# A change to a kernel

A Trainium2 kernel in Tile. Each change is traced through the code before it is run; then its result is given, and at the end why.

## The inputs

From the reference program:

~~~python
kernel_name = 'mk_conv_preact_d2_conv_nchw8_5b6c1f'
def setup_inputs(seed: int = 0):
    np.random.seed(seed)
    _w = jnp.asarray
    def _rec_inputs():
        import jax
        import jax.numpy as jnp
        _gk = jax.random.key(seed)
        x = 0.4999 + 0.2886 * jax.random.normal(jax.random.fold_in(_gk, 1), (32, 8, 256, 256), jnp.float32)
        return x
    x = _rec_inputs()
    def _L0_conv_setup():
        import jax, jax.numpy as jnp
        import numpy as np
        B, C_IN, C_OUT, HID, H, W = (32, 8, 8, 128, 256, 256)
        R, EPS, BETA, STEPS = (3.9, 0.3, 0.15, 15)
        GATE_HID = 8
        def _conv(x, w, b=None, groups=1):
            kh, kw = (w.shape[-2], w.shape[-1])
            y = jax.lax.conv_general_dilated(x, w, window_strides=(1, 1), padding=[(kh // 2, kh // 2), (kw // 2, kw // 2)], dimension_numbers=('NCHW', 'OIHW', 'NCHW'), feature_group_count=groups)
            if b is not None:
                y = y + b[None, :, None, None]
            return y
        key = jax.random.key(seed)
        ks = jax.random.split(key, 10)
        x = jax.random.uniform(ks[0], (B, C_IN, H, W), dtype=jnp.float32)
        K_raw = jnp.abs(jax.random.uniform(ks[1], (C_OUT, 1, 3, 3), dtype=jnp.float32))
        K_local = K_raw / K_raw.sum(axis=(-1, -2), keepdims=True)
        s = 0.05
        Wp = jax.random.normal(ks[2], (HID, C_IN, 3, 3), dtype=jnp.float32) * s
        bp = jax.random.normal(ks[3], (HID,), dtype=jnp.float32) * s
        Wu = jax.random.normal(ks[4], (C_OUT, HID, 1, 1), dtype=jnp.float32) * s
        bu = jax.random.normal(ks[5], (C_OUT,), dtype=jnp.float32) * s
        gate_in = C_IN + 2 * C_OUT
        Wg1 = jax.random.normal(ks[6], (GATE_HID, gate_in, 3, 3), dtype=jnp.float32) * s
        bg1 = jax.random.normal(ks[7], (GATE_HID,), dtype=jnp.float32) * s
        Wg2 = jax.random.normal(ks[8], (C_OUT, GATE_HID, 1, 1), dtype=jnp.float32) * s
        bg2 = jax.random.normal(ks[9], (C_OUT,), dtype=jnp.float32) * s
        return dict(x=x, K_local=K_local, Wp=Wp, bp=bp, Wu=Wu, bu=bu, Wg1=Wg1, bg1=bg1, Wg2=Wg2, bg2=bg2)
    _L0_conv_all = _L0_conv_setup()
    _L0_conv_in = {k: v for k, v in _L0_conv_all.items() if k in ('K_local', 'Wp', 'bp', 'Wu', 'bu', 'Wg1', 'bg1', 'Wg2', 'bg2', )}
    del _L0_conv_all
    def _L1_conv_setup():
        import jax
        import jax.numpy as jnp
        from jax import lax
        import numpy as np
        MAX_Q = 127.0
        def _quantize(v, scale):
            return jnp.clip(jnp.round(v * scale), -MAX_Q, MAX_Q)
        key = jax.random.key(seed)
        kx, kw, kb = jax.random.split(key, 3)
        x = jax.random.normal(kx, (32, 8, 384, 384), dtype=jnp.float32)
        weight = jax.random.normal(kw, (8, 8, 3, 3), dtype=jnp.float32) * 0.1
        bias = jax.random.normal(kb, (8,), dtype=jnp.float32) * 0.01
        return {'x': x, 'weight': weight, 'bias': bias}
    _L1_conv_all = _L1_conv_setup()
    _L1_conv_in = {k: v for k, v in _L1_conv_all.items() if k in ('weight', 'bias', )}
    del _L1_conv_all
    return {
        "x": x,
        "L0_conv_K_local": _L0_conv_in["K_local"],
        "L0_conv_Wp": _L0_conv_in["Wp"],
        "L0_conv_bp": _L0_conv_in["bp"],
        "L0_conv_Wu": _L0_conv_in["Wu"],
        "L0_conv_bu": _L0_conv_in["bu"],
        "L0_conv_Wg1": _L0_conv_in["Wg1"],
        "L0_conv_bg1": _L0_conv_in["bg1"],
        "L0_conv_Wg2": _L0_conv_in["Wg2"],
        "L0_conv_bg2": _L0_conv_in["bg2"],
        "L1_conv_weight": _L1_conv_in["weight"],
        "L1_conv_bias": _L1_conv_in["bias"],
    }
~~~

## The kernel

This version passes the check below. Parts that the changes do not touch are left out, as marked.

~~~python
from contextlib import ExitStack
import numpy as np
import concourse.bass as bass
import concourse.tile as tile
from concourse import mybir
from concourse._compat import with_exitstack
F32 = mybir.dt.float32
BF16 = mybir.dt.bfloat16
F32R = mybir.dt.float32r
AF = mybir.ActivationFunctionType
ALU = mybir.AluOpType
AX = mybir.AxisListType
DRAM = bass.MemoryType.DRAM
PSUM = bass.MemoryType.PSUM
P = 128
C = 8
H = W = 256
HID = 128
R_CML, EPS_CML, BETA, STEPS = 3.9, 0.3, 0.15, 15
GN_EPS = 1e-5
MAX_Q = 127.0
ROUND = 1.5 * 2.0**23
NB = 19
STEP = 14
PW = W + 2
PROWS = 268
ROW = 2 * C * PW
R4 = 32
NT = 9
TSTEP = 28
NJ = W // 4
GB = 4
NBUF = 3 * GB
FLOOR = -1.0e12
K_M, K_A, K_B, K_MASK, K_JUNK, K_GRP = 0, 384, 512, 640, 644, 646
K_COLS = 650
# ... lines 37 to 57 left out
def _patches(kl):
    q, r = np.arange(P) // R4, 2 * (np.arange(P) % 16) + np.arange(P) // 16 % 2
    dq, ky = q[:, None] - q[None, :], r[:, None] - r[None, :] + 1
    upper = (q >= 2)[:, None] & np.ones((P, P), bool)
    kxs = [dq + 2, dq, np.where(upper, dq - 2, dq + 4)]
    out, centre = np.zeros((P, kl.shape[0], 3, P), np.float32), np.zeros((P, 3, P), np.float32)
    for i, kx in enumerate(kxs):
        ok = (kx >= 0) & (kx <= 2) & (ky >= 0) & (ky <= 2)
        for c in range(kl.shape[0]):
            out[:, c, i, :] = np.where(ok, kl[c][ky.clip(0, 2), kx.clip(0, 2)], 0.0)
        centre[:, i, :] = (kx == 1) & (ky == 1)
    return out, centre
# ... lines 70 to 85 left out
):
    nc = tc.nc
    B = x.shape[0]
    V, S, G, T = nc.vector, nc.scalar, nc.gpsimd, nc.tensor
    def dram_ap(t, offset, dims):
        return bass.AP(t.tensor, t.offset + offset, dims)
    cp = ctx.enter_context(tc.tile_pool(name="const", bufs=1))
    dp = ctx.enter_context(tc.tile_pool(name="scratch", bufs=1, space=DRAM))
    masks = cp.tile([P, 4], F32, name="masks")
    sel_a = cp.tile([P, P], F32, name="sel_a")
    sel_b = cp.tile([P, P], F32, name="sel_b")
    avg = cp.tile([P, P], F32, name="avg")
    mhalf = cp.tile([P, 4], F32, name="mhalf")
    lw = cp.tile([P, C, 3, P], F32, name="lw")
    junk = cp.tile([P, 2], F32, name="junk")
    grp = cp.tile([P, 4], F32, name="grp")
    mean_x = cp.tile([P, B, 4], F32, name="mean_x")
    rstd_x = cp.tile([P, B, 4], F32, name="rstd_x")
    gw = cp.tile([P, 9, P], F32, name="gw")
    gw2 = cp.tile([P, P], F32, name="gw2")
    qw = cp.tile([P, 3, P], BF16, name="qw")
    wp_hi = cp.tile([P, 3, HID], F32R, name="wp_hi")
    wp_lo = cp.tile([P, 3, HID], F32R, name="wp_lo")
    wu_z = cp.tile([HID, 56], F32, name="wu_z")
    bp_sb = cp.tile([P, 1], F32, name="bp_sb")
    bv = cp.tile([P, 4], F32, name="bv")
    sw = cp.tile([P, 1], F32, name="sw")
    mean_y = cp.tile([P, B], F32, name="mean_y")
    rstd_y = cp.tile([P, B], F32, name="rstd_y")
    dev_y = cp.tile([P, B], F32, name="dev_y")
    zt = cp.tile([P, 64], F32, name="zt")
    xp_s = [dp.tile([PROWS, 2, C, PW], F32, name=f"xp_s{i}") for i in range(NBUF)]
    xq_s = [dp.tile([C, H, 4, NJ], F32, name=f"xq_s{i}") for i in range(NBUF)]
    cm_s = [dp.tile([PROWS, C, W], F32, name=f"cm_s{i}") for i in range(NBUF)]
    nc_s = [dp.tile([PROWS, C, W], F32, name=f"nc_s{i}") for i in range(NBUF)]
    y_s = [dp.tile([PROWS, C, W], F32, name=f"y_s{b}") for b in range(B)]
    with tc.tile_pool(name="prep", bufs=1) as pp, tc.tile_pool(name="prep2", bufs=2) as pp2:
        kt = pp.tile([P, K_COLS], F32, name="kt")
        nc.sync.dma_start(kt, konst)
        nc.sync.dma_start(lw, kloc)
        kc = pp.tile([P, 3, P], F32, name="kc")
        nc.sync.dma_start(kc, kcen)
        g1 = pp.tile([P, 216], F32, name="g1")
        nc.sync.dma_start(g1, wg1)
        g2 = pp.tile([P, C], F32, name="g2")
        nc.sync.dma_start(g2, wg2)
        wl = pp.tile([P, 72], F32, name="wl")
        nc.sync.dma_start(wl, w1)
        wp32 = pp.tile([P, 3, HID], F32, name="wp32")
# ... lines 135 to 146 left out
        ):
            k = 64 if w == W else 43
            for row, m in ((0, 1), (257, 5), (262, 5), (267, 1)):
                borders.append(
                    (
                        dram_ap(t, row * n * w, [[w, m * n], [k, w // k], [1, k]]),
                        zt[: m * n, :k].unsqueeze(1).to_broadcast([m * n, w // k, k]),
                    )
                )
        for _ in range(4 * GB):
            nc.scalar.dma_start(*borders.pop(0))
        V.tensor_copy(masks, kt[:, K_MASK : K_MASK + 4])
        V.tensor_copy(junk, kt[:, K_JUNK : K_JUNK + 2])
        V.tensor_copy(grp, kt[:, K_GRP : K_GRP + 4])
        V.tensor_copy(sel_a, kt[:, K_A : K_A + P])
# ... lines 162 to 164 left out
        lin = -R_CML * (1.0 - BETA)
        V.tensor_scalar(kc, kc, lin * (1.0 - EPS_CML), None, ALU.mult)
        for c in range(C):
            V.scalar_tensor_tensor(lw[:, c], lw[:, c], lin * EPS_CML, kc, ALU.mult, ALU.add)
        def blocks(dst, src, off):
            for dy in range(3):
                t = kt[:, K_M + dy * P : K_M + (dy + 1) * P].rearrange("p (r o) -> p r o", o=C)
                w = src[:, off(dy) : off(dy) + C].unsqueeze(1).to_broadcast([P, 16, C])
                if dy == 0:
                    V.tensor_tensor(dst.rearrange("p (r o) -> p r o", o=C), t, w, ALU.mult)
                else:
                    tmp = pp2.tile([P, P], F32, name="tmp", tag="tmp")
                    V.tensor_tensor(tmp.rearrange("p (r o) -> p r o", o=C), t, w, ALU.mult)
                    V.tensor_tensor(dst, dst, tmp, ALU.add)
        for s in range(3):
            for dx in range(3):
                blocks(gw[:, s * 3 + dx, :], g1, lambda dy: ((s * 3 + dy) * 3 + dx) * C)
        V.tensor_tensor(
            gw2.rearrange("p (r o) -> p r o", o=C),
            kt[:, K_M + P : K_M + 2 * P].rearrange("p (r o) -> p r o", o=C),
            g2.unsqueeze(1).to_broadcast([P, 16, C]),
            ALU.mult,
        )
        wmax = pp.tile([P, 1], F32, name="wmax")
        V.tensor_reduce(wmax, wl, AX.X, ALU.max, apply_absolute_value=True)
        wall = pp.tile([P, 1], F32, name="wall")
        G.partition_all_reduce(wall, wmax, P, bass.bass_isa.ReduceOp.max)
        V.reciprocal(sw, wall)
        V.tensor_scalar(sw, sw, MAX_Q, None, ALU.mult)
        V.tensor_scalar(wl, wl, sw, None, ALU.mult)
        V.tensor_scalar(wl, wl, ROUND, ROUND, ALU.add, ALU.subtract)
        V.tensor_scalar(wl, wl, MAX_Q, -MAX_Q, ALU.min, ALU.max)
        for dx in range(3):
            t32 = pp2.tile([P, P], F32, name="t32", tag="t32")
            blocks(t32, wl, lambda dy: (dy * 3 + dx) * C)
            V.tensor_copy(qw[:, dx, :], t32)
    with ExitStack() as one:
        one.enter_context(tc.manual_schedule(engines={mybir.EngineType.PE}))
        pool = lambda name, bufs, **kw: one.enter_context(
            tc.tile_pool(name=name, bufs=bufs, reuse_waits="tile", **kw)
        )
        hp, xp, sp2, gp, bp2 = pool("hp", 12), pool("xp", 4), pool("sp2", 1), pool("gp", 3), pool("bp2", 2)
        st, imp, wk, wk1, np_ = pool("st", 2), pool("imp", 3), pool("wk", 2), pool("wk1", 2), pool("np", 1)
        ps_c, ps_a = pool("ps_c", 6, space=PSUM), pool("ps_a", 2, space=PSUM)
        fixed = lambda shape, name, dt=F32: np_.tile(shape, dt, name=name)
        hi, lo = fixed([P, 2, 2, PW], "hi", F32R), fixed([P, 2, 2, PW], "lo", F32R)
        xnbs = [fixed([P, 2, PW], f"xnb{i}") for i in range(2)]
        cmbs = [fixed([P, 2, PW], f"cmb{i}") for i in range(3)]
        nbs = [fixed([P, 2, PW], f"nb{i}") for i in range(3)]
        for t in (hi, lo):
            for w in (0, PW - 1):
                G.memset(t[:, :, :, w].bitcast(F32), 0.0)
        for t in (*xnbs, *cmbs, *nbs):
            for w in (0, PW - 1):
                G.memset(t[:, :, w], 0.0)
        TU = 2 * NT
        m_a = [fixed([P, TU, NJ + 2], f"m_a{i}") for i in range(2)]
        m_b = [fixed([P, TU, NJ + 1], f"m_b{i}") for i in range(2)]
        d_a = [fixed([P, TU, NJ], f"d_a{i}") for i in range(4)]
        d_b = [fixed([P, TU, NJ + 1], f"d_b{i}") for i in range(4)]
        for t in m_a:
            G.memset(t[:, :, 0], 0.0)
            G.memset(t[:, :, NJ + 1], 0.0)
        for t in d_b:
            G.memset(t[:, :, 0], 0.0)
            G.memset(t[:, :, NJ], 0.0)
        def normalise(jobs):
            def begin(b, gs):
                xrs = []
                for g in gs:
                    xr = xp.tile([P, 2, 2, W], F32, name="xr", tag="xr")
                    nc.sync.dma_start(
                        xr.rearrange("p c h w -> p (c h) w"),
                        dram_ap(x, (b * C + 2 * g) * H * W, [[W, P], [P * W, 4], [1, W]]),
                    )
                    xrs.append(xr)
                return b, gs, xrs
            def take(b, gs, xrs):
                mv = st.tile([P, 2, 2], F32, name="mv", tag="mv")
                stats = st.tile([P, 2, 2, 6], F32, name="stats", tag="stats")
                for i, xr in enumerate(xrs):
                    for j in range(2):
                        V.bn_stats(stats[:, i, j, :], xr[:, j].rearrange("p h w -> p (h w)"))
                    V.bn_aggr(mv[:, i, :], stats[:, i].rearrange("p j s -> p (j s)"))
                return b, gs, xrs, mv
            def scale(b, gs, xrs, mv):
                n = len(gs)
                m = mean_x[:, b, gs[0] : gs[0] + n]
                pm = ps_c.tile([P, 512], F32, name="pm", tag="pt")
                T.matmul(pm[:, 0:n], avg, mv[:, :n, 0], start=True, stop=True)
                V.tensor_copy(m, pm[:, 0:n])
                e = st.tile([P, 2], F32, name="e", tag="e")[:, :n]
                V.tensor_tensor(e, mv[:, :n, 0], m, ALU.subtract)
                V.tensor_tensor(e, e, e, ALU.mult)
                V.tensor_tensor(e, e, mv[:, :n, 1], ALU.add)
                return e
            def stores(b, g, xq):
                for h in range(2):
# ... lines 263 to 266 left out
                for h in range(2):
                    for j, src in enumerate((hi, lo)):
                        nc.sync.dma_start(
                            dram_ap(
                                xp_s[b % NBUF],
                                (1 + P * h) * ROW + (C * j + 2 * g) * PW,
                                [[ROW, P], [PW, 2], [1, PW]],
                            ),
                            src.bitcast(F32)[:, :, h, :],
                        )
                ready.add((b, g))
            def end(b, gs, xrs, e):
                n = len(gs)
                pv = ps_c.tile([P, 512], F32, name="pv", tag="pt")
                T.matmul(pv[:, 0:n], avg, e, start=True, stop=True)
                rstd = rstd_x[:, b, gs[0] : gs[0] + n]
                V.tensor_scalar(rstd, pv[:, 0:n], GN_EPS, None, ALU.add)
                G.tensor_tensor(rstd, rstd, mhalf[:, 0:n], ALU.pow)
                for g, xr in zip(gs, xrs):
                    flat = xr.rearrange("p c h w -> p (c h w)")
                    V.tensor_scalar(
                        flat, flat, mean_x[:, b, g : g + 1], rstd_x[:, b, g : g + 1],
                        ALU.subtract, ALU.mult,
                    )
                    xq = sp2.tile([P, 2, 2, 4, NJ], F32, name="xq", tag="xq")
                    S.activation(
                        xq.rearrange("p c h q j -> p (c h) q j"),
                        xr.rearrange("p c h (j q) -> p (c h) q j", q=4),
                        AF.Copy,
                    )
                    inner = lambda t: t[:, :, :, 1 : 1 + W]
                    V.tensor_copy(inner(hi), xr)
                    G.tensor_tensor(inner(lo), xr, inner(hi).bitcast(F32), ALU.subtract)
                    yield 0.5
                    stores(b, g, xq)
                    yield 0.5
            ahead = None
            for job in [*jobs, None]:
                now = begin(*job) if job else None
                yield 0.5
                if ahead:
                    e = scale(*ahead)
                    yield 1.0
                    yield from end(*ahead[:3], e)
                ahead = take(*now) if job else None
                yield 0.5
        NG = B // GB
        ready = set()
        def lattice(g):
            def load(u):
                c, out, dmas = u % C, [], []
                assert all((u // C * GB + i, c // 2) in ready for i in range(GB))
                for s in range(2):
                    i = (2 * u + s) % 4
                    da, db = d_a[i], d_b[i]
                    for k in range(2):
                        src = xq_s[((u // C) * GB + 2 * s + k) % NBUF]
                        ts = slice(NT * k, NT * k + NT)
                        for i in range(8):
                            q, odd = divmod(i, 2)
                            dims = [[2 * W, 16], [TSTEP * W, NT], [1, NJ]]
                            dmas.append(
                                (
                                    da[16 * i : 16 * i + 16, ts, :],
                                    dram_ap(src, (c * H + odd) * W + q * NJ, dims),
                                )
                            )
                    dmas.append((db[R4:, :, 0:NJ], da[: P - R4, :, :]))
                    dmas.append((db[:R4, :, 1 : 1 + NJ], da[P - R4 :, :, :]))
                    out.append((da, db))
                return out, dmas
            def begin(ds, ts):
                (da, _), (_, db) = ds
                V.scalar_tensor_tensor(
                    m_a[0][:, ts, 1 : 1 + NJ], da[:, ts, :], 1.0, da[:, ts, :], ALU.subtract, ALU.mult
                )
                V.scalar_tensor_tensor(m_b[1][:, ts, :], db[:, ts, :], 1.0, db[:, ts, :], ALU.subtract, ALU.mult)
                for t in (*ds[0], *ds[1]):
                    S.activation(t[:, ts, :], t[:, ts, :], AF.Copy, scale=BETA)
            def store(b, c, fmt, t, k):
                dmas = []
                for q in range(4):
                    o = 1 if fmt == "b" and q == 0 else 0
                    phase = (q if fmt == "a" else (q + 3) % 4) * NJ
                    for odd in range(2):
                        part = R4 * q + 16 * odd
                        dst = dram_ap(
                            cm_s[b % NBUF],
                            ((3 + odd) * C + c) * W + phase,
                            [[2 * C * W, 14], [TSTEP * C * W, NT], [1, NJ]],
                        )
                        dmas.append((dst, t[part + 1 : part + 15, NT * k : NT * k + NT, o : o + NJ]))
                qs = ((0, 4, 0, 0),) if fmt == "a" else ((0, 1, 3, 1), (1, 4, 0, 0))
                for i, row, tile_ in ((0, 0, 0), (15, H - 2, NT - 1)):
                    for q0, q1, phase, o in qs:
                        dst = dram_ap(
                            cm_s[b % NBUF],
                            ((1 + row) * C + c) * W + phase * NJ,
                            [[NJ, q1 - q0], [C * W, 2], [1, NJ]],
                        )
                        dmas.append(
                            (dst, t[R4 * q0 + i : R4 * q1 : 16, NT * k + tile_, o : o + NJ])
                        )
                return dmas
            def background(n):
                for _ in range(min(n, len(later))):
                    nc.sync.dma_start(*later.pop(0))
                    n -= 1
                    issued[0] += 1
                if g == 0 and units.keys() - {0}:
                    for _ in range(min(n, len(borders))):
                        nc.sync.dma_start(*borders.pop(0))
            def exchange(t, k):
                above, below = slice(NT * k, NT * k + NT - 1), slice(NT * k + 1, NT * k + NT)
                nc.sync.dma_start(t[0::16, below, :], t[14::16, above, :])
                nc.sync.dma_start(t[15::16, above, :], t[1::16, below, :])
            tiles = [slice(6 * i, 6 * i + 6) for i in range(3)]
            if g == 0:
                units[0], dmas = load(0)
                for d in dmas:
                    nc.sync.dma_start(*d)
                for ts in tiles:
                    begin(units[0], ts)
            for c in range(C):
                u = g * C + c
                ds = units[u]
                for step in range(STEPS):
                    if step == 7 and u + 1 < NG * C:
                        units[u + 1], dmas = load(u + 1)
                        later.extend(dmas)
                    if step == STEPS - 1:
                        background(len(later))
                    for i, ts in enumerate(tiles):
                        jobs = []
                        for s in range(2):
                            a2b = (step + s) % 2 == 0
                            n = NJ + 1 if a2b else NJ
                            pt = ps_c.tile([P, 512], F32, name="pt", tag="pt")
                            jobs.append((s, a2b, n, pt[:, : 6 * n].rearrange("p (t j) -> p t j", j=n)))
                        for part in range(3):
                            for s, a2b, n, pt in jobs:
                                own = m_a[s][:, ts, 1 : 2 + NJ] if a2b else m_b[s][:, ts, 0:NJ]
                                beside = m_a[s][:, ts, 0 : 1 + NJ] if a2b else m_b[s][:, ts, 1 : 1 + NJ]
                                low = a2b == (part != 1)
                                half = slice(0, 64) if low else slice(64, P)
                                k = 2 if part == 2 else 0 if a2b else 1
                                T.matmul(
                                    pt[half], lw[:, c, k, half], beside if part == 2 else own,
                                    start=part < 2, stop=part > 0,
                                )
                        for s, a2b, n, pt in jobs:
                            gt = gp.tile([P, 6 * (NJ + 1)], F32, name="gt", tag="gt")
                            gt = gt[:, : 6 * n].rearrange("p (t j) -> p t j", j=n)
                            d = ds[s][1 if a2b else 0]
                            V.scalar_tensor_tensor(gt, pt, FLOOR, d[:, ts, :], ALU.max, ALU.add)
                            if step == STEPS - 1:
                                V.tensor_scalar(d[:, ts, :], gt, 0.0001, 1.0 - 0.0001, ALU.max, ALU.min)
                                continue
                            to = m_b[s][:, ts, :] if a2b else m_a[s][:, ts, 1 : 1 + NJ]
                            V.scalar_tensor_tensor(to, gt, 1.0, gt, ALU.subtract, ALU.mult)
                            if a2b:
                                edge = m_b[s][:, ts, 0 : NJ + 1 : NJ]
                                G.tensor_tensor(
                                    edge, edge, junk.unsqueeze(1).to_broadcast([P, 6, 2]), ALU.mult
                                )
                        for s, a2b, n, pt in jobs:
                            for k in range(2):
                                if i != k + 1:
                                    continue
                                if step == STEPS - 1:
                                    b = g * GB + 2 * s + k
                                    later.extend(store(b, c, "b" if a2b else "a", ds[s][1 if a2b else 0], k))
                                elif not a2b:
                                    exchange(m_a[s], k)
                        if step == STEPS - 1 and u + 1 in units:
                            begin(units[u + 1], ts)
                        background(3)
                    yield 5.91
# ... lines 445 to 447 left out
        ROWS = ((2, 4, 10, 12, 3, 5, 11, 13), (1, 6, 8, 14, 7, 9))
        FIRST, LAST = (2, 4, 10, 12), (1, 7, 9, 14)
        RUNS = (
# ... lines 451 to 453 left out
        def rows(b, p, part):
            im = imp.tile([P, 2, 4, PW], F32R, name="im", tag="im")
            if p == 9:
                for q in range(2):
# ... lines 458 to 460 left out
                    )
                return im
            for q, runs in enumerate(RUNS[part]):
                for first, n, at in runs:
                    for k in range(2):
                        nc.sync.dma_start(
                            im.bitcast(F32)[64 * q : 64 * q + 48, k, at : at + n, :],
                            dram_ap(
                                xp_s[b % NBUF],
                                (28 * p + STEP * k + first - 1) * ROW,
                                [[PW, 48], [ROW, n], [1, PW]],
                            ),
                        )
            return im
        loaded = {}
        def nca(b):
            def hidden(pair):
                phs = [ps_c.tile([P, 512], F32, name="ph", tag="pt") for _ in pair]
                n = pair[0].shape[1] * W
                for dx in range(3):
                    for w in (wp_hi, wp_lo):
                        for i, (ph, rhs) in enumerate(zip(phs, pair)):
                            T.matmul(
                                ph[:, :n].rearrange("p (h w) -> p h w", w=W),
                                w[64 * i : 64 * i + 48, dx, :],
                                rhs[:, :, dx : dx + W],
                                start=(dx == 0 and w is wp_hi),
                                stop=(dx == 2 and w is wp_lo),
                            )
                hs = []
                for ph in phs:
                    h = hp.tile([P, 512], F32, name="h", tag="h")
                    S.activation(h[:, :n], ph[:, :n], AF.Relu, bias=bp_sb)
                    hs.append(h)
                return hs
            def place(acc, rr, h, cols, first, last):
                g, i = rr // 4, rr % 4
                T.matmul(
                    acc[32 * g : 32 * g + 32, :cols], wu_z[:, 24 - 8 * i : 56 - 8 * i], h,
                    start=first, stop=last,
                )
            def products(acc, part, hs):
                for rr in ROWS[part]:
                    place(acc, rr, hs[rr], 512, rr in FIRST, rr in LAST)
            pend = done = None
            def drain():
                acc, p, part, hs = pend
                products(acc, part, hs)
                if part == 1:
                    o = wk.tile([P, 2, W], F32, name="nca", tag="nca", bufs=3)
                    S.activation(
                        o, acc.rearrange("p (k w) -> p k w", w=W), AF.Sigmoid, bias=bv[:, 2:3]
                    )
                    return (
                        dram_ap(
                            nc_s[b % NBUF],
# ... lines 517 to 522 left out
            for p in range(9):
                for part in range(2):
                    im = ahead
                    ahead = rows(b, p + part, 1 - part)
                    hs = {}
                    for i in range(4 - part):
                        two = hidden([im[64 * q : 64 * q + 48, :, i, :] for q in range(2)])
                        for q, runs in enumerate(RUNS[part]):
                            first, n, at = runs[0] if i < runs[0][1] else runs[1]
                            hs[first + i - at] = two[q]
                        if i == 1 and pend:
                            if done:
# ... lines 535 to 537 left out
                            yield 4.8
                        elif i == 1 or i == 3 - part:
                            yield 1.4 * (i % 2 + 1)
                    if part == 0:
                        acc = ps_a.tile([P, 512], F32, name="acc", tag="acc")
                    pend = (acc, p, part, hs)
            im = ahead
            if all((b + 1, g) in ready for g in range(4)):
# ... lines 546 to 552 left out
            acc = ps_a.tile([P, 512], F32, name="acc", tag="acc")
# ... lines 554 to 556 left out
            o = wk.tile([P, 2, W], F32, name="nca", tag="nca", bufs=3)
# ... lines 558 to 560 left out
        def scales(b):
            sc = st.tile([P, 4], F32, name="sc", tag="sc")
            pick = st.tile([P, 4], F32, name="pick", tag="pick")
            for i, t in enumerate((mean_x, rstd_x)):
                V.tensor_tensor(pick, t[:, b, :], grp, ALU.mult)
                V.tensor_reduce(sc[:, i : i + 1], pick, AX.X, ALU.add)
            for i in range(2):
                V.tensor_tensor(sc[:, 2 + i : 3 + i], sc[:, 0:1], masks[:, 2 + i : 3 + i], ALU.mult)
            return sc
        def stage(b, p, sc):
            k0, n = 2 * p, (2 if p < 9 else 1)
            xnb, cmb, nb = xnbs[p % 2], cmbs[(10 * b + p) % 3], nbs[(10 * b + p) % 3]
            nc.sync.dma_start(
# ... lines 574 to 576 left out
            cq = bp2.tile([P, 2, W], F32, name="cq", tag="cq")
# ... lines 578 to 581 left out
            xb = bp2.tile([P, 2, W], F32, name="xb", tag="xb", bufs=3)
            if p in (0, 9):
                G.memset(xb, 0.0)
            for k in range(n):
                r0, r1_ = (1 if k0 + k == 0 else 0), (16 if k0 + k < NB - 1 else 5)
                nc.sync.dma_start(
                    xb[r0 * C : r1_ * C, k, :],
# ... lines 589 to 593 left out
                )
            return xnb, xb, cmb, nb, cq, k0, n, sc
        def arrange(xnb, xb, cmb, nb, cq, k0, n, sc):
            for k in range(n):
# ... lines 598 to 601 left out
            for k in range(n):
                i = 2 if k0 + k == 0 else 3 if k0 + k == NB - 1 else 0
                V.tensor_scalar(
                    xnb[:, k, 1 : 1 + W], xb[:, k, :], sc[:, i : i + 1], sc[:, 1:2],
                    ALU.subtract, ALU.mult,
                )
            d = wk1.tile([P, 2, W], F32, name="d", tag="d")
            nin = nb[:, :n, 1 : 1 + W]
            G.tensor_tensor(d[:, :n, :], cmb[:, :n, 1 : 1 + W], nin, ALU.subtract)
            G.tensor_tensor(xb[:, :n, :], xb[:, :n, :], nin, ALU.add)
            return xnb, cmb, nb, d, xb
        staged = {}
        def begin_gate(b):
            sc = scales(b)
            return sc, stage(b, 0, sc)
        def gate(b):
            st_a = st.tile([P, 9, 6], F32, name="st_a", tag="st_a")
            st_b = st.tile([P, 6], F32, name="st_b", tag="st_b")
            mx = st.tile([P, 10], F32, name="mx", tag="mx")
            mn = st.tile([P, 10], F32, name="mn", tag="mn")
            def finish(p, r1, d, f):
                k0, n = 2 * p, (2 if p < 9 else 1)
                cols = n * W
                three = lambda t: t[:, :cols].rearrange("p (k w) -> p k w", w=W)
                pg = ps_c.tile([P, 512], F32, name="pg", tag="pt")
                for half in (slice(0, 64), slice(64, P)):
                    T.matmul(pg[half, :cols], gw2[:, half], r1[:, :cols], start=True, stop=True)
                gt = wk.tile([P, 512], F32, name="gate", tag="gate", bufs=3)
                S.activation(gt[:, :cols], pg[:, :cols], AF.Sigmoid, bias=bv[:, 1:2])
                y = gt
                V.tensor_tensor(three(y), three(gt), d[:, :n, :], ALU.mult)
                V.tensor_tensor(three(y), three(y), f[:, :n, :], ALU.add)
                rows = STEP if p < 9 else 4
                to_store = (
                    dram_ap(
# ... lines 637 to 639 left out
                )
                V.bn_stats(st_a[:, p, :] if p < 9 else st_b, y[:, :cols])
                V.tensor_reduce(mx[:, p : p + 1], y[:, :cols], AX.X, ALU.max)
                V.tensor_reduce(mn[:, p : p + 1], y[:, :cols], AX.X, ALU.min)
                return to_store
            last = done = None
            if b not in staged:
                staged[b] = begin_gate(b)
                yield 2.0
                staged[b] = staged[b][0], arrange(*staged[b][1])
            sc, ahead = staged.pop(b)
            for p in range(10):
                n = 2 if p < 9 else 1
                xnb, cmb, nb, d, f = ahead
                pa = ps_a.tile([P, 512], F32, name="pa", tag="acc")
                three = pa[:, : n * W].rearrange("p (k w) -> p k w", w=W)
                i = 0
                for s, t in ((0, xnb), (1, cmb), (2, nb)):
                    if s == 2 and p < 9:
                        ahead = arrange(*ahead)
                    elif s == 2 and b + 1 in staged:
                        staged[b + 1] = staged[b + 1][0], arrange(*staged[b + 1][1])
                    for dx in range(3):
                        for half in (slice(0, 64), slice(64, P)):
                            T.matmul(
                                three[half], gw[:, s * 3 + dx, half], t[:, :n, dx : dx + W],
                                start=(i == 0), stop=(i == 8),
                            )
# ... lines 668 to 672 left out
                    if s == 0 and p < 9:
                        ahead = stage(b, p + 1, sc)
                    elif s == 0 and (b + 1) % GB:
                        staged[b + 1] = begin_gate(b + 1)
                    if s == 1 and sums:
                        sums.pop(0)()
                    if s == 2:
                        r1 = wk.tile([P, 512], F32, name="r1", tag="r1")
                        S.activation(r1[:, : n * W], pa[:, : n * W], AF.Relu, bias=bv[:, 0:1])
                        last = (p, r1, d, f)
                    yield 3.5 if s == 0 and p else 2.6
            if done:
                nc.sync.dma_start(*done)
            done = finish(*last)
            yield 0.9
            nc.sync.dma_start(*done)
            ma = st.tile([P, 2], F32, name="ma", tag="ma")
            mb = st.tile([P, 2], F32, name="mb", tag="mb")
            e = st.tile([P, 2], F32, name="e2", tag="e2")
            m, rstd = mean_y[:, b : b + 1], rstd_y[:, b : b + 1]
            def total(a, c):
                pm = ps_c.tile([P, 512], F32, name="pm", tag="pt")
                T.matmul(pm[:, 0:1], sel_a, a, start=True, stop=False)
                T.matmul(pm[:, 0:1], sel_b, c, start=False, stop=True)
                return pm[:, 0:1]
            def gather():
                V.bn_aggr(ma, st_a.rearrange("p k s -> p (k s)"))
                V.bn_aggr(mb, st_b)
            def means():
                V.tensor_copy(m, total(ma[:, 0:1], mb[:, 0:1]))
                for i, t in enumerate((ma, mb)):
                    V.tensor_tensor(e[:, i : i + 1], t[:, 0:1], m, ALU.subtract)
                    V.tensor_tensor(e[:, i : i + 1], e[:, i : i + 1], e[:, i : i + 1], ALU.mult)
                    V.tensor_tensor(e[:, i : i + 1], e[:, i : i + 1], t[:, 1:2], ALU.add)
            def deviations():
                V.tensor_scalar(rstd, total(e[:, 0:1], e[:, 1:2]), GN_EPS, None, ALU.add)
                G.tensor_tensor(rstd, rstd, mhalf[:, 0:1], ALU.pow)
                d = st.tile([P, 6], F32, name="dv", tag="dv")
# ... lines 711 to 715 left out
                for i in range(2):
                    lo_, hi_ = d[:, 2 * i + 1 : 2 * i + 2], d[:, 2 * i : 2 * i + 1]
                    V.tensor_scalar(lo_, lo_, -1.0, None, ALU.mult)
                    V.tensor_tensor(d[:, 4 + i : 5 + i], hi_, lo_, ALU.max)
                    V.tensor_tensor(
                        d[:, 4 + i : 5 + i], d[:, 4 + i : 5 + i], masks[:, i : i + 1], ALU.mult
                    )
                V.tensor_tensor(d[:, 4:5], d[:, 4:5], d[:, 5:6], ALU.max)
                V.tensor_tensor(dev_y[:, b : b + 1], d[:, 4:5], rstd, ALU.mult)
            sums.extend((gather, means, deviations))
        def chain(*gens):
            for gen in gens:
                yield from gen
        def together(main, t_main, filler, t_filler):
            done_m = done_f = 0.0
            for w in main:
                done_m += w
                while filler and done_f * t_main < done_m * t_filler:
                    try:
                        done_f += next(filler)
                    except StopIteration:
                        filler = None
            if filler:
                for _ in filler:
                    pass
        def both(a, t_a, b, t_b):
            done_a = done_b = 0.0
            while a or b:
                if b is None or a and done_a * t_b <= done_b * t_a:
                    w = next(a, None)
                    if w is None:
                        a = None
                        continue
                    done_a += w
                else:
                    w = next(b, None)
                    if w is None:
                        b = None
                        continue
                    done_b += w
                yield w
        def prep(g, groups=((0, 1), (2, 3))):
            return normalise([(b, gs) for gs in groups for b in range(g * GB, g * GB + GB)])
        def images(f, g):
            for b in range(g * GB, g * GB + GB):
                yield from f(b)
        units, later, issued, stored, sums = {}, [], [0], {}, []
        def after(g, gen):
            while issued[0] < stored[g]:
                yield 4.0
            yield from gen
        T_NCA, T_GATE, T_PREP, T_LATTICE = 520.0, 340.0, 34.0, 8 * 45 * 1.97
        for _ in prep(0, ((0,),)):
# ... lines 769 to 780 left out
        for _ in images(gate, NG - 1):
# ... lines 782 to 784 left out
    with ExitStack() as two:
        two.enter_context(tc.manual_schedule())
        pool = lambda name, bufs, **kw: two.enter_context(
            tc.tile_pool(name=name, bufs=bufs, reuse_waits="tile", **kw)
        )
        tp, qp, op, sp, yp = pool("tp", 2), pool("qp", 1), pool("op", 4), pool("sp", 1), pool("yp", 4)
        ps = pool("ps", 8, space=PSUM)
        def load(b):
            y = yp.tile([P, NB, W], F32, name="yb", tag="yb")
            (nc.sync if b < 4 else nc.scalar).dma_start(
                y, dram_ap(y_s[b], 0, [[W, P], [STEP * C * W, NB], [1, W]])
            )
            return y
        ys = {b: load(b) for b in range(4)}
        gmax = sp.tile([P, 1], F32, name="gmax")
        V.tensor_reduce(gmax, dev_y, AX.X, ALU.max)
        gall = sp.tile([P, 1], F32, name="gall")
        G.partition_all_reduce(gall, gmax, P, bass.bass_isa.ReduceOp.max)
        sx = sp.tile([P, 1], F32, name="sx")
        V.reciprocal(sx, gall)
        V.tensor_scalar(sx, sx, MAX_Q, None, ALU.mult)
        inv = sp.tile([P, 1], F32, name="inv")
        V.tensor_tensor(inv, sx, sw, ALU.mult)
        V.reciprocal(inv, inv)
        qs = sp.tile([P, B], F32, name="qs")
        V.tensor_scalar(qs, rstd_y, sx, None, ALU.mult)
        qwm = sp.tile([P, 2, 3, P], BF16, name="qwm")
        for i in range(2):
            V.tensor_scalar(qwm[:, i], qw, masks[:, 2 + i : 3 + i], None, ALU.mult)
        qt = [[qp.tile([P, n, PW], BF16, name=f"qt{i}{j}") for j, n in enumerate((10, 9))] for i in range(2)]
# ... lines 815 to 817 left out
        HALVES = ((0, 10), (10, NB))
        def scaled(b, y, h):
            h0, h1 = HALVES[h]
            t = tp.tile([P, 10, W], F32, name="tq", tag="tq")[:, : h1 - h0, :]
            V.tensor_scalar(
                t, y[:, h0:h1, :], mean_y[:, b : b + 1], qs[:, b : b + 1], ALU.subtract, ALU.mult
            )
            V.tensor_scalar(t, t, ROUND, ROUND - MAX_Q, ALU.add, ALU.max)
            return t
        def quantised(b, t, h):
            for k0, k1 in ((0, 10),) if h == 0 else ((0, 8), (8, 9)):
                V.tensor_scalar(
                    qt[b % 2][h][:, k0:k1, 1 : 1 + W], t[:, k0:k1, :], ROUND + MAX_Q, ROUND,
                    ALU.min, ALU.subtract,
                )
        def convolved(b, h):
            h0, h1 = HALVES[h]
            o = op.tile([P, 10, W], F32, name="ob", tag="ob")
            for k0 in range(0, h1 - h0, 2):
                n = min(2, h1 - h0 - k0)
                pt = ps.tile([P, 512], F32, name="pt2", tag="pt2")
# ... lines 839 to 853 left out
        def store(queue, b, o, h, ks):
            for k in ks:
                rows = STEP if k < NB - 1 else 4
                queue.dma_start(
                    dram_ap(out, b * C * H * W + STEP * k * W, [[W, rows], [H * W, C], [1, W]]),
                    o[C : C + rows * C, k - HALVES[h][0], :],
                )
# ... lines 861 to 886 left out
):
# ... lines 888 to 890 left out
    rep = lambda v: np.tile(v, (16, 1))
# ... lines 892 to 914 left out
    aps = [
        nc.dram_tensor(f"in_{k}_dram", v.shape, mybir.dt.from_np(v.dtype), kind="ExternalInput").ap()
        for k, v in ins.items()
    ]
    aps.append(nc.dram_tensor("out_0_dram", a(x).shape, F32, kind="ExternalOutput").ap())
# ... lines 920 to 924 left out
~~~

## The check

Each version is built for the chip and then run in the instruction-level simulator with its race detector on. The run must end, and the outputs must be finite and agree with the reference within bounds. A version can fail by a data race, a semaphore race, a deadlock, NaN or inf, wrong values, a read of memory that it has not written, or a refusal by the build. The simulator fills memory that was never written with NaN and refuses most reads of bytes that still belong to an earlier tile. Tile gives a tile its slot at its first write; tiles of one tag take their slots in the order in which the code first writes them, while other ready work may be reordered; a deadlock over slots is found when the kernel is built. The race detector takes semaphore waits and drains, with what follows from them, as order. Queue order serves between TensorE's matmuls and transposes, except in the row-tile case below; on another engine it does not order a compute instruction's write after an earlier compute instruction's read, whatever the distance. It also counts as data races, when nothing orders them, two engines on one PSUM bank and 32-partition quadrant, reads included; two matmuls from different row tiles of one tiling mode into one bank and quadrant; and two Pool instructions in which different Q7 cores both read or both write the same 16 partitions, the cores being counted from each operand's start partition. A wait on an engine's compute instruction covers its earlier compute instructions. Most reads of SBUF or PSUM bytes last written under another tensor's name are refused, padding included.

## Change 1, to the kernel above

~~~diff
--- before.py
+++ after.py
@@ -205,7 +205,7 @@
         )
         hp, xp, sp2, gp, bp2 = pool("hp", 12), pool("xp", 4), pool("sp2", 1), pool("gp", 3), pool("bp2", 2)
         st, imp, wk, wk1, np_ = pool("st", 2), pool("imp", 3), pool("wk", 2), pool("wk1", 2), pool("np", 1)
-        ps_c, ps_a = pool("ps_c", 6, space=PSUM), pool("ps_a", 2, space=PSUM)
+        ps_c, ps_a = pool("ps_c", 1, space=PSUM), pool("ps_a", 2, space=PSUM)
         fixed = lambda shape, name, dt=F32: np_.tile(shape, dt, name=name)
         hi, lo = fixed([P, 2, 2, PW], "hi", F32R), fixed([P, 2, 2, PW], "lo", F32R)
         xnbs = [fixed([P, 2, PW], f"xnb{i}") for i in range(2)]
@@ -250,7 +250,7 @@
             def scale(b, gs, xrs, mv):
                 n = len(gs)
                 m = mean_x[:, b, gs[0] : gs[0] + n]
-                pm = ps_c.tile([P, 512], F32, name="pm", tag="pt")
+                pm = bank()[1]
                 T.matmul(pm[:, 0:n], avg, mv[:, :n, 0], start=True, stop=True)
                 V.tensor_copy(m, pm[:, 0:n])
                 e = st.tile([P, 2], F32, name="e", tag="e")[:, :n]
@@ -277,7 +277,7 @@
                 ready.add((b, g))
             def end(b, gs, xrs, e):
                 n = len(gs)
-                pv = ps_c.tile([P, 512], F32, name="pv", tag="pt")
+                pv = bank()[1]
                 T.matmul(pv[:, 0:n], avg, e, start=True, stop=True)
                 rstd = rstd_x[:, b, gs[0] : gs[0] + n]
                 V.tensor_scalar(rstd, pv[:, 0:n], GN_EPS, None, ALU.add)
@@ -312,6 +312,11 @@
                 yield 0.5
         NG = B // GB
         ready = set()
+        turn_of = [0]
+        def bank(which=None):
+            if which is None:
+                which = turn_of[0] = (turn_of[0] + 1) % 6
+            return which, ps_c.tile([P, 512], F32, name="pt", tag=f"pt{which}")
         def lattice(g):
             def load(u):
                 c, out, dmas = u % C, [], []
@@ -396,24 +401,38 @@
                         later.extend(dmas)
                     if step == STEPS - 1:
                         background(len(later))
+                    def blocks_of(i, s, pt, diagonal, first):
+                        ts, a2b, n = tiles[i], (step + s) % 2 == 0, NJ + (step + s + 1) % 2
+                        pt = pt[:, : 6 * n].rearrange("p (t j) -> p t j", j=n)
+                        own = m_a[s][:, ts, 1 : 2 + NJ] if a2b else m_b[s][:, ts, 0:NJ]
+                        beside = m_a[s][:, ts, 0 : 1 + NJ] if a2b else m_b[s][:, ts, 1 : 1 + NJ]
+                        k = 0 if a2b else 1
+                        low, high = slice(0, 64), slice(64, P)
+                        if diagonal:
+                            parts = ((low, low, k, own), (high, high, k, own))
+                        elif a2b:
+                            parts = ((low, high, k, own), (high, low, 2, beside))
+                        else:
+                            parts = ((high, low, k, own), (low, high, 2, beside))
+                        for src, dst, w, rhs in parts:
+                            T.matmul(
+                                pt[dst], lw[src, c, w, dst], rhs[src], start=first, stop=not first
+                            )
+                        return s, a2b, n, pt
+                    banks = {}
+                    def turn(i, first):
+                        if first:
+                            banks[i] = [bank(), bank()]
+                        return [
+                            blocks_of(i, s, bank(banks[i][s][0])[1], (s == 0) == first, first)
+                            if not first
+                            else blocks_of(i, s, banks[i][s][1], (s == 0) == first, first)
+                            for s in range(2)
+                        ]
+                    TURNS = (((0, True), (1, True), (0, False)), ((2, True), (1, False)), ((2, False),))
                     for i, ts in enumerate(tiles):
-                        jobs = []
-                        for s in range(2):
-                            a2b = (step + s) % 2 == 0
-                            n = NJ + 1 if a2b else NJ
-                            pt = ps_c.tile([P, 512], F32, name="pt", tag="pt")
-                            jobs.append((s, a2b, n, pt[:, : 6 * n].rearrange("p (t j) -> p t j", j=n)))
-                        for part in range(3):
-                            for s, a2b, n, pt in jobs:
-                                own = m_a[s][:, ts, 1 : 2 + NJ] if a2b else m_b[s][:, ts, 0:NJ]
-                                beside = m_a[s][:, ts, 0 : 1 + NJ] if a2b else m_b[s][:, ts, 1 : 1 + NJ]
-                                low = a2b == (part != 1)
-                                half = slice(0, 64) if low else slice(64, P)
-                                k = 2 if part == 2 else 0 if a2b else 1
-                                T.matmul(
-                                    pt[half], lw[:, c, k, half], beside if part == 2 else own,
-                                    start=part < 2, stop=part > 0,
-                                )
+                        for t in TURNS[i]:
+                            jobs = turn(*t)
                         for s, a2b, n, pt in jobs:
                             gt = gp.tile([P, 6 * (NJ + 1)], F32, name="gt", tag="gt")
                             gt = gt[:, : 6 * n].rearrange("p (t j) -> p t j", j=n)
@@ -475,7 +494,7 @@
         loaded = {}
         def nca(b):
             def hidden(pair):
-                phs = [ps_c.tile([P, 512], F32, name="ph", tag="pt") for _ in pair]
+                phs = [bank()[1] for _ in pair]
                 n = pair[0].shape[1] * W
                 for dx in range(3):
                     for w in (wp_hi, wp_lo):
@@ -623,7 +642,7 @@
                 k0, n = 2 * p, (2 if p < 9 else 1)
                 cols = n * W
                 three = lambda t: t[:, :cols].rearrange("p (k w) -> p k w", w=W)
-                pg = ps_c.tile([P, 512], F32, name="pg", tag="pt")
+                pg = bank()[1]
                 for half in (slice(0, 64), slice(64, P)):
                     T.matmul(pg[half, :cols], gw2[:, half], r1[:, :cols], start=True, stop=True)
                 gt = wk.tile([P, 512], F32, name="gate", tag="gate", bufs=3)
@@ -691,7 +710,7 @@
             e = st.tile([P, 2], F32, name="e2", tag="e2")
             m, rstd = mean_y[:, b : b + 1], rstd_y[:, b : b + 1]
             def total(a, c):
-                pm = ps_c.tile([P, 512], F32, name="pm", tag="pt")
+                pm = bank()[1]
                 T.matmul(pm[:, 0:1], sel_a, a, start=True, stop=False)
                 T.matmul(pm[:, 0:1], sel_b, c, start=False, stop=True)
                 return pm[:, 0:1]
~~~

### Trace

1. Hunks in order.
- Hunk 1: `ps_c` goes from `bufs` 6 to 1; `ps_a` keeps 2.
- Hunks 2, 3: `pm` in `scale` and `pv` in `end` come from `bank()[1]`.
- Hunk 4: new `turn_of` and `bank(which)`, which always calls `ps_c.tile([P, 512], F32, name="pt", tag=f"pt{which}")`; tags pt0..pt5, one slot each.
- Hunk 5: the three lattice matmuls per job (K = 128, 64 output partitions) become four matmuls with K = 64 (`lw[src, c, w, dst]`, `rhs[src]`), issued in two turns ordered by `TURNS`; the second turn writes `bank(banks[i][s][0])[1]`.
- Hunks 6, 7, 8: `phs`, `pg` and `pm` in `total` come from `bank()[1]`.

2. Space. Six tags × 1 slot × 2 KiB, plus two `acc` slots, is 8 banks of 8, the same total as before. `bank` is defined after `normalise` but the generators run later, so the name resolves.

3. Single-tile users. `scale`, `end`, `finish` and `total` take one new tile, write it with `start=True`, read it at once. `hidden` takes two consecutive tags, so its row tiles (partitions 0-47 and 64-111) land in different banks. The lattice yields only after all three `i` are done, so no other generator takes a tag while a lattice tile is waiting for its second turn. These uses close.

4. Does the block split cover the old sums? For `a2b`, the old code wrote the low half from `lw[:, c, 0, low]` × `own` over all 128 rows; new: (low, low) plus (high, low). The old high half was `lw[:, c, 0, high]` × `own` plus `lw[:, c, 2, high]` × `beside`; new: (high, high, 0), and (low, high, 2, beside) when `parts` are read as `(src, dst)`. Reading the printed tuple: `(low, high, k, own)` is src low, dst high, and `(high, low, 2, beside)` is src high, dst low. Checking the old code again: `low = a2b == (part != 1)` gives, for `a2b`, part 0 low, part 1 high, part 2 low, so `beside` fed the low half. Corrected: low = (low, low, 0) + (high, low, 2); high = (high, high, 0) + (low, high, 0). Omitted are (high, low, 0) and (low, low, 2). In `_patches`, `kxs[0] = dq + 2` with src q ≥ 2 and dst q ≤ 1 gives dq ≥ 1, kx ≥ 3, so zero; `kxs[2]` for src q ≤ 1 is dq + 4 ≥ 3 with dst low, so zero. For `not a2b`, `kxs[1] = dq` is negative for src low, dst high, and `dq - 2` is negative for src high, dst high. The split is algebraically complete, provided both turns add into one tile.

5. Running `TURNS` for one step, with `turn_of` at 0.
- i = 0, `(0, True)`: tiles A0 (pt1), A1 (pt2). s = 0 diagonal, s = 1 off-diagonal, all `start=True, stop=False`. Each pair writes low and high halves: different quadrants.
- `(1, True)`: B0 (pt3), B1 (pt4), likewise.
- `(0, False)`: `bank(banks[0][0][0])[1]` is `bank(1)`, which executes `ps_c.tile(...)` again and gives a new tile A0' of tag pt1; `bank(2)` gives A1'. The matmuls have `start=False, stop=True`. `jobs` now holds A0', A1'.
- i = 1: `(2, True)` takes pt5, pt0; `(1, False)` makes new tiles on pt3, pt4.
- i = 2: `(2, False)` makes new tiles on pt5, pt0.
Every step consumes six turns, so the pattern repeats on step 7 and step 14, shifted only by what other generators took between yields.

6. Deadlock over slots? A0' needs the one slot of pt1, held by A0. A0 has no reader: its accessors are its two first-turn matmuls, which precede A0' in code order. It releases when they complete. The next step's first-turn tile on pt1 waits for the VectorE read of A0', which depends on earlier matmuls, on `gt` and on the drive tile `d`. No cycle forms.

7. Row-tile race? Low half of pt1 is written from rows 0-63 in the first turn and rows 64-127 in the second: different row tiles into one bank and quadrant, which the check counts as a race on queue order alone. Here the second write is the first write of a new tile, placed after the release of A0, which depends on A0's matmuls. The re-allocation is what supplies a wait on the earlier matmuls. How that wait is emitted between two TensorE instructions is not printed; the construction with a turn in between points to this as its purpose. A race is possible only if that wait is dropped.

8. What does the second turn add onto? The Trainium skill, page "PSUM — Partial Sum Buffer", states that a matmul without `first_mm` adds where the written-bit is set and overwrites where it is clear, and that the bits belong to physical PSUM, so tensors aliasing a bank share them. First turn on pt1: matmul one clears the bits of quadrants 0-1 and sets its columns (6 × 65 = 390 for `a2b`, 384 otherwise); matmul two does so for quadrants 2-3 without touching 0-1. With `bufs` 1, A0' sits in the same bank with the same `n`. The bits are set, so on the chip the second turn adds onto A0's data and the sum is right.

9. Is that accumulation a legal access under the check? The bytes being added to were last written through tile A0. A0' is a different tile and no instruction has written it before its `start=False` matmul: the line `blocks_of(i, s, bank(banks[i][s][0])[1], ...)` hands over a fresh tile, not `banks[i][s][1]`. Adding where the bit is set consumes the old value, which still belongs to the earlier tile. The check refuses most reads of bytes that still belong to an earlier tile. Both tiles are requested with `name="pt"`, but they are two `tile()` calls, and the rule speaks of tiles. In the passing code each half got `start=True` inside the same tile before its `start=False` matmul, so this access is new. It occurs in the first lattice step, `(0, False)`, s = 0, on every schedule.

10. Remaining places. `lw[src, c, w, dst]` and `rhs[src]` both start at partition 0 or both at 64, and outputs start at PSUM partition 0 or 64: legal tile positions, fp32, under 512 columns. The first-turn groups never receive a `stop` in their own tile; the same page notes that `last_mm` has no observable effect on hardware, and any builder check on open groups is not printed. Reordering: `(1, True)` and `(2, True)` read `m_a`/`m_b` slices of tiles 1 and 2 earlier, and second turns read `m_*[s][:, ts]` before VectorE writes the opposite buffer; slices `ts` are disjoint and `exchange` writes are tracked in code order, coming after all reads of the source of that step, since it targets `m_a[s]` when `m_b[s]` is the source. Parts of `lattice`, `nca` and `finish` are left out and do not decide anything here.

11. Weighing. Space, slots and algebra close. The access that does not close is the `start=False` matmul into a newly allocated tile whose bank holds the previous tile's partial sum; it is met on the first step regardless of schedule. A row-tile race at the same instruction is only possible, and a build refusal of a group without a start is less supported. A pass would need the accumulate not to count as a read. The forecast is a refused read of bytes belonging to an earlier tile.

Verdict before the run: it reads memory that it has not written, or goes out of bounds (chance of passing: 27 in 100).

### Result

The version read memory that it had not written, or went out of bounds.

~~~text
RuntimeError: Attempt to read data for psum tensor pt_597 (id: 13) accessed memory that's potentially conflicting with
  - pt_585 (line 319, id: 9)
~~~

## Trying a fix

Step 9 found it. The tensor read, `pt_597` (id 13), is the fresh tile that `bank(banks[i][s][0])[1]` makes for a second turn; `pt_585` (id 9) is the earlier tile whose bytes its `start=False` matmul adds onto. Handing back `banks[i][s][1]` would leave two row tiles ordered only by the queue, so this fix gives the halves separate banks and a VectorE sum.

~~~diff
--- before.py
+++ after.py
@@ -402,5 +402,5 @@
                     if step == STEPS - 1:
                         background(len(later))
-                    def blocks_of(i, s, pt, diagonal, first):
+                    def blocks_of(i, s, pt, diagonal):
                         ts, a2b, n = tiles[i], (step + s) % 2 == 0, NJ + (step + s + 1) % 2
                         pt = pt[:, : 6 * n].rearrange("p (t j) -> p t j", j=n)
@@ -417,26 +417,20 @@
                         for src, dst, w, rhs in parts:
                             T.matmul(
-                                pt[dst], lw[src, c, w, dst], rhs[src], start=first, stop=not first
+                                pt[dst], lw[src, c, w, dst], rhs[src], start=True, stop=True
                             )
                         return s, a2b, n, pt
-                    banks = {}
                     def turn(i, first):
-                        if first:
-                            banks[i] = [bank(), bank()]
-                        return [
-                            blocks_of(i, s, bank(banks[i][s][0])[1], (s == 0) == first, first)
-                            if not first
-                            else blocks_of(i, s, banks[i][s][1], (s == 0) == first, first)
-                            for s in range(2)
+                        return [blocks_of(i, s, bank()[1], (s == 0) == first) for s in range(2)]
+                    for i, ts in enumerate(tiles):
+                        jobs = [
+                            (*one_[:3], (one_[3], two_[3]))
+                            for one_, two_ in zip(turn(i, True), turn(i, False))
                         ]
-                    TURNS = (((0, True), (1, True), (0, False)), ((2, True), (1, False)), ((2, False),))
-                    for i, ts in enumerate(tiles):
-                        for t in TURNS[i]:
-                            jobs = turn(*t)
                         for s, a2b, n, pt in jobs:
                             gt = gp.tile([P, 6 * (NJ + 1)], F32, name="gt", tag="gt")
                             gt = gt[:, : 6 * n].rearrange("p (t j) -> p t j", j=n)
                             d = ds[s][1 if a2b else 0]
-                            V.scalar_tensor_tensor(gt, pt, FLOOR, d[:, ts, :], ALU.max, ALU.add)
+                            V.scalar_tensor_tensor(gt, pt[0], FLOOR, d[:, ts, :], ALU.max, ALU.add)
+                            V.scalar_tensor_tensor(gt, pt[1], FLOOR, gt, ALU.max, ALU.add)
                             if step == STEPS - 1:
                                 V.tensor_scalar(d[:, ts, :], gt, 0.0001, 1.0 - 0.0001, ALU.max, ALU.min)
~~~

Every lattice matmul now starts and stops in its own tile, with its two row tiles in different quadrants, so nothing is read through an old name. Each `i` takes four of six tags and VectorE reads all four before the next `i`, so the slots close and the total stays 8 banks. The remaining risks are the changed rounding order over 15 chaotic steps, the floor applied to each half, and a race that the refusal hid; all look modest. Chance of passing: 80 in 100.

The patched version passed the check.

The run confirms that separate banks, each started in its own tile and summed on VectorE, meet the check; the patched version was not run on a chip. This cures the fault. Two lattice matmuls share each tile, one per half, and each starts and stops there. The patch gives up the staggered `TURNS` and the PSUM addition of turns, and adds a VectorE operation per job. No second place shows.

## Why change 1 failed

The rule that decides is the check's: most reads of bytes that still belong to an earlier tile are refused, and a `start=False` matmul onto set written-bits counts as such a read. Before the change, each half got its `start=part < 2` matmul in the same tile that later accumulated, and all matmuls of a half spanned the same 128 rows.

The Trainium skill, page "PSUM — Partial Sum Buffer", states that written-bits belong to physical PSUM and are shared by tensors aliasing a bank, so on a chip the sum would likely come out right if the release wait orders the row tiles (not run).

The trace in hindsight. Step 9 decided it. Step 10's claim that `exchange` comes after all reads of that step's source is false: the exchange at `i == 1` is issued before the `(2, False)` turn, and it is harmless because it touches `m_a[s]` while that turn reads `m_b[s]`. The result settles one doubt, that the accumulation onto another tile's bytes is refused; the build refusal of a group without a start that step 11 weighed is not what stopped the version. Step 7 rested on a guess about how the re-allocation emits the wait between TensorE instructions. The result does not report that race, and the patched version avoids the question within a tile: each bank half is written from one row tile, and VectorE reads the bank before its tag is used again.

To carry over. When a change splits a PSUM accumulation into turns, check that every `start=False` matmul writes the same tile object that received the `start=True` matmul; a second `tile()` call on a one-slot tag shares the bank but not the ownership.
